# A change to a kernel

A Trainium2 kernel in raw Bass. Each change is traced through the code before it is run; then its result is given, and at the end why.

## The inputs

From the reference program:

~~~python
kernel_name = 'mk_seq_preln_d1_jaxref_r8_c0f7f3'
~~~

The reference program's inputs, by name, type and shape:

~~~text
L0_attn_x: float32 [4, 512, 128]
L0_attn_W_rvk: float32 [384, 128]
L0_attn_W_out: float32 [128, 128]
L0_attn_time_decay: float32 [128]
L0_attn_time_first: float32 [128]
L0_ffn_Wqkv: float32 [6, 128, 3072]
L0_ffn_q_scale: float32 [6, 64]
L0_ffn_k_scale: float32 [6, 64]
L0_ffn_Wo: float32 [6, 1024, 128]
L0_ffn_ln_g: float32 [6, 128]
L0_ffn_ln_b: float32 [6, 128]
L0_ffn_W1: float32 [6, 128, 682]
L0_ffn_b1: float32 [6, 682]
L0_ffn_W2: float32 [6, 341, 128]
L0_ffn_b2: float32 [6, 128]
~~~

## The kernel

This version passes the check below. Parts that the changes do not touch are left out, as marked.

~~~python
from contextlib import ExitStack
import numpy as np
import concourse.bass as bass
from concourse import mybir
F32 = mybir.dt.float32
F32R = mybir.dt.float32r
BF16 = mybir.dt.bfloat16
I32 = mybir.dt.int32
ALU = mybir.AluOpType
ACT = mybir.ActivationFunctionType
AX = mybir.AxisListType
P = 128
BATCH, SEQ = 4, 512
DEPTH, HEADS, DH, WINDOW = 6, 16, 64, 32
INNER = HEADS * DH
NBLK = SEQ // P
NWIN = P // WINDOW
ITEMS = DEPTH * BATCH
BLOCKS = ITEMS * NBLK
# ... lines 20 to 24 left out
PAIRS = HEADS // 2
DIM_INNER = int(P * 4 * 2 / 3)
HID = [P, P, DIM_INNER - 2 * P]
NHID = len(HID)
# ... lines 29 to 32 left out
def shape_constants():
    ident = np.eye(P, dtype=np.float32)
    center = (np.eye(P) - 1.0 / P).astype(np.float32)
    half = np.arange(0, DH, 2, dtype=np.float32)
    inv_freq = (1.0 / np.float32(10000.0) ** (half / np.float32(DH))).astype(np.float32)
    t = np.arange(SEQ, dtype=np.float32)
    freqs = t[:, None] * inv_freq[None, :]
    base = (half + np.float32(0.4 * DH)) / np.float32(1.4 * DH)
    power = (t - SEQ // 2) / np.float32(WINDOW // 2)
# ... lines 42 to 58 left out
    return {"ident": ident, "center": center, "rot": rot,
            "mask": np.ascontiguousarray(mask.astype(np.float32))}
def need(eng, sem, value, most=None):
    value = value if most is None else min(value, most)
    if value > 0:
        eng.wait_ge(sem, value)
# ... lines 65 to 72 left out
class SplitWeights:
    SLOTS = 8
    def __init__(self, sb, sem):
        self.raw = sb("w_raw", [P, 2, CHUNK])
        self.hi, self.lo = sb("w_hi", [P, self.SLOTS, CHUNK], F32R), sb("w_lo", [P, self.SLOTS, CHUNK], F32R)
# ... lines 78 to 82 left out
    def load(self, sp, w_qkv, layer, c):
        need(sp, self.raw_used, W_CHUNKS * layer + c - 1)
        columns = slice(WEIGHT_ORDER[c] * CHUNK, (WEIGHT_ORDER[c] + 1) * CHUNK)
        sp.dma_start(self.raw[:, c % 2, :], w_qkv[layer, :, columns]).then_inc(self.raw_loaded[c % 2], 16)
    def split(self, pool, layer, c):
        n = self.slot(layer, c)
        pool.wait_ge(self.raw_loaded[c % 2], 16 * (W_CHUNKS // 2) * layer + 16 * (c // 2 + 1))
        pool.tensor_scalar(self.hi[:, n, :], self.raw[:, c % 2, :], 1.0, 0.0, ALU.mult, ALU.add).then_inc(self.hi_ready, 1)
        pool.wait_ge(self.hi_ready, W_CHUNKS * layer + c + 1)
        pool.tensor_tensor(self.lo[:, n, :], self.raw[:, c % 2, :], self.hi[:, n, :].bitcast(F32),
                           ALU.subtract).then_inc(self.raw_used, 1)
# ... lines 94 to 98 left out
def load_rows(sp, qk_rows, q_scale, k_scale, layer, loaded):
    h = DH // 2
    for kind, src in ((0, q_scale), (2, k_scale)):
        rows, swap = qk_rows[:, layer % 2, kind, :], qk_rows[:, layer % 2, kind + 1, :]
        for dst, lo, hi in ((rows, 0, DH), (swap[:, 0:h], h, DH), (swap[:, h:DH], 0, h)):
            sp.dma_start(dst, src[layer:layer + 1, lo:hi].to_broadcast([P, hi - lo])).then_inc(loaded, 16)
def build(nc, x, w_rvk, w_out, time_decay, time_first, w_qkv, q_scale, k_scale, w_o, ln_g, ln_b,
          w_1, b_1, w_2, b_2, ident_in, center_in, rot_in, mask_in, out):
    x_res_dram = nc.dram_tensor("x_res_scratch", (P, BATCH, SEQ), F32, kind="Internal").ap()
    with ExitStack() as whole:
        def sb(name, shape, dt=F32, ctx=whole):
            return ctx.enter_context(nc.sbuf_tensor(name, shape, dt))
# ... lines 111 to 113 left out
        wide = whole.enter_context(nc.psum_tensor("wide", [P, 2, 512], F32))
        bank += [wide[:, 0, :], wide[:, 1, :]]
        ident = sb("ident", [P, P])
        center = sb("center", [P, P])
        mean_col = sb("mean_col", [P, 1])
        x_state = sb("x_state", [P, BATCH, SEQ])
# ... lines 120 to 126 left out
        time_mixing(nc, weights, w_qkv, bank, x, w_rvk, w_out, time_decay, time_first, q_scale, k_scale,
                    ln_g, ln_b, b_1, b_2, ident_in, center_in, rot_in, mask_in, ident, center,
                    mean_col, x_state, vecs, qk_rows, rot, mask_bf, ident_bf, x_res_dram)
        transformer(nc, bank, wide, weights, w_qkv, q_scale, k_scale, w_o, w_1, w_2, ident, center, mean_col, x_state, vecs,
                    qk_rows, rot, mask_bf, ident_bf, (B1_UP, B1_GATE, B2, LN_G, LN_B), x_res_dram, out)
def time_mixing(nc, weights, w_qkv, bank, x, w_rvk, w_out, time_decay, time_first, q_scale, k_scale,
                ln_g, ln_b, b_1, b_2, ident_in, center_in, rot_in, mask_in, ident, center,
# ... lines 134 to 136 left out
    with ExitStack() as ctx:
        def sb(name, shape, dt=F32):
            return ctx.enter_context(nc.sbuf_tensor("mix_" + name, shape, dt))
# ... lines 140 to 151 left out
        xn_t, x_t = sb("xn_t", [P, 2, SEQ]), sb("x_t", [P, BATCH, SEQ])
        k_s, v_s, er = sb("k_s", [P, 2, SEQ]), sb("v_s", [P, 2, SEQ]), sb("er", [P, 2, SEQ])
        pp, aa, bb = (sb(name, [P, 2, SEQ + 1]) for name in ("pp", "aa", "bb"))
        xd, yd, e1, e2, f1, f2, rwkv, x_res, xc, xsq = (sb(name, [P, 2, SEQ]) for name in (
            "xd", "yd", "e1", "e2", "f1", "f2", "rwkv", "x_res", "xc", "xsq"))
        e2v, f1a, f2v, f1b, num, den, rden = (sb(name, [P, SEQ]) for name in (
# ... lines 158 to 179 left out
        def _(sp):
# ... lines 181 to 184 left out
            sp.dma_start(ident[:], ident_in).then_inc(loaded_w, 16)
# ... lines 186 to 200 left out
            for part in range(2):
                for j in range(NHID):
                    lo, c = part * DIM_INNER + j * P, part * NHID + j
                    sp.dma_start(vec_rows[DEPTH * c:DEPTH * (c + 1), 0:HID[j]],
                                 b_1[:, lo:lo + HID[j]]).then_inc(loaded_v, 16)
# ... lines 206 to 215 left out
        def _(pool):
            seq = Chain(pool, pool_seq)
            def newton(b):
# ... lines 219 to 222 left out
                for n in range(3):
                    seq(pool.tensor_tensor(s, v_, y, ALU.mult))
                    seq(pool.tensor_tensor(s, s, y, ALU.mult))
                    seq(pool.tensor_scalar(s, s, -0.5, 1.5, ALU.mult, ALU.add))
# ... lines 227 to 238 left out
        def _(dve):
            seq = Chain(dve, dve_seq)
            def root(v_, y, s, w, signal=None):
                seq(dve.tensor_scalar(y.bitcast(I32), v_.bitcast(I32), -0.5, float(0x5F3759DF), ALU.mult, ALU.add))
                seq(dve.tensor_tensor(s, v_, y, ALU.mult))
                seq(dve.tensor_tensor(w, s, y, ALU.mult))
                seq(dve.scalar_tensor_tensor(s, w, -10.0 / 3.0, w, ALU.add, ALU.mult))
                seq(dve.scalar_tensor_tensor(y, s, 5.0, y, ALU.add, ALU.mult))
                seq(dve.tensor_tensor(s, v_, y, ALU.mult))
                seq(dve.scalar_tensor_tensor(w, s, -27.0 / 1024.0, y, ALU.mult, ALU.mult))
                last = dve.scalar_tensor_tensor(y, w, 9.0 / 16.0, y, ALU.add, ALU.mult)
# ... lines 250 to 253 left out
            def statistics(lo, hi):
                for j in range(lo, hi):
                    dve.bn_stats(stats[:, j, :], x_nat[:, j, :]).then_inc(dve_seq, 1)
                seq.count += hi - lo
                dve.wait_ge(dve_seq, seq.count)
                for j in range(lo, hi):
                    dve.bn_aggr(mv[:, j, :], stats[:, j, :]).then_inc(dve_seq, 1)
                seq.count += hi - lo
                dve.wait_ge(dve_seq, seq.count)
                seq(dve.tensor_scalar(var[:, lo:hi], mv[:, lo:hi, 1], EPS, None, ALU.add))
                root(var[:, lo:hi], rstd[:, lo:hi], root_s[:, lo:hi], root_w[:, lo:hi])
            def layer_norm(b):
                if not real(b):
                    return
                for j in range(b * NBLK, (b + 1) * NBLK):
                    dve.tensor_scalar(xn[:, j, :], x_nat[:, j, :], mv[:, j, 0:1],
                                      rstd[:, j:j + 1], ALU.subtract, ALU.mult).then_inc(xn_ready, 1)
            def scan_maximum(b):
# ... lines 272 to 275 left out
                dve.tensor_tensor_scan(pp[:, p, 1:], w_neg[:].to_broadcast([P, SEQ]), k_s[:, p],
                                       NEG_BIG, ALU.add, ALU.max).then_inc(pp_ready, 1)
                dve.wait_ge(pp_ready, b + 1)
                need(dve, e1_ready, b - 1)
                dve.scalar_tensor_tensor(xd[:, p], pp[:, p, 0:SEQ], w_neg[:], k_s[:, p], ALU.add,
                                         ALU.subtract).then_inc(xd_ready, 1)
                need(dve, f1_ready, b - 1)
                dve.scalar_tensor_tensor(yd[:, p], k_s[:, p], first[:], pp[:, p, 0:SEQ], ALU.add,
                                         ALU.subtract).then_inc(yd_ready, 1)
            def scan_state(b):
# ... lines 286 to 290 left out
                dve.tensor_tensor_scan(bb[:, p, 1:], e1[:, p], e2[:, p], 0.0, ALU.mult, ALU.add).then_inc(bb_ready, 1)
                dve.wait_ge(e2v_ready, b + 1)
                dve.tensor_tensor_scan(aa[:, p, 1:], e1[:, p], e2v[:], 0.0, ALU.mult, ALU.add).then_inc(aa_ready, 1)
            def weigh_output(b):
# ... lines 295 to 299 left out
                dve.tensor_tensor(f1b[:], f1[:, p], bb[:, p, 0:SEQ], ALU.mult).then_inc(f1b_ready, 1)
                dve.wait_ge(aa_ready, b + 1)
                dve.tensor_tensor(f1a[:], f1[:, p], aa[:, p, 0:SEQ], ALU.mult).then_inc(f1a_ready, 1)
                dve.wait_ge(f1b_ready, b + 1)
                dve.tensor_tensor(den[:], f1b[:], f2[:, p], ALU.add).then_inc(den_ready, 1)
                dve.wait_ge(f1a_ready, b + 1)
                dve.wait_ge(f2v_ready, b + 1)
                dve.tensor_tensor(num[:], f1a[:], f2v[:], ALU.add).then_inc(num_ready, 1)
                dve.wait_ge(er_ready, b + 1)
                dve.wait_ge(den_ready, b + 1)
                dve.scalar_tensor_tensor(den[:], er[:, p], 1.0, den[:], ALU.add, ALU.mult).then_inc(den2_ready, 1)
# ... lines 311 to 317 left out
            def residual(b):
# ... lines 319 to 325 left out
                dve.tensor_tensor(x_res[:, p], bank[5][:], x_t[:, b], ALU.add).then_inc(res_ready, 1)
            def seed(b):
# ... lines 328 to 332 left out
                seq(dve.tensor_scalar(var2[:, p], bank[7][:, 0:NBLK], EPS, None, ALU.add))
                dve.tensor_scalar(rstd2[:, p].bitcast(I32), var2[:, p].bitcast(I32), -0.5, float(0x5F3759DF),
                                  ALU.mult, ALU.add).then_inc(seeded, 1)
# ... lines 336 to 369 left out
            seq(dve.tensor_scalar(var2[:, p], bank[7][:, 0:NBLK], EPS, None, ALU.add))
# ... lines 371 to 374 left out
        def _(act):
            def take_x(b):
# ... lines 377 to 380 left out
                act.copy(xn_t[:, b % 2], bank[0][:]).then_inc(xt_evac, 1)
                act.wait_ge(xt_ready, 2 * b + 2)
                act.copy(x_t[:, b], bank[1][:]).then_inc(xt_evac, 1)
            def take_k(b):
# ... lines 385 to 388 left out
                act.copy(k_s[:, b % 2], bank[2][:]).then_inc(k_evac, 1)
            def take_vr(b):
# ... lines 391 to 394 left out
                act.copy(v_s[:, b % 2], bank[3][:]).then_inc(v_evac, 1)
# ... lines 396 to 418 left out
            def take_centred(b):
# ... lines 420 to 425 left out
                act.copy(xc[:, p], bank[6][:]).then_inc(cen_evac, 1)
# ... lines 427 to 429 left out
            act.copy(w_rvk_t[:].rearrange("p j c -> p (j c)"), bank[7][:, 0:3 * P]).then_inc(w_t_evac, 1)
# ... lines 431 to 438 left out
            act.copy(w_out_t[:], bank[7][:, 3 * P:4 * P]).then_inc(w_t_evac, 1)
            act.copy(ident_bf[:], ident[:]).then_inc(bf_ready, 1)
            act.wait_ge(loaded_t, 16 * N_TABLE_LOADS)
            act.copy(mask_bf[:].rearrange("p a c -> p (a c)"), mask_f[:].rearrange("p a c -> p (a c)")).then_inc(bf_ready, 1)
# ... lines 443 to 449 left out
            act.copy(vecs[:].rearrange("p c l -> p (c l)"), bank[1][:, 0:N_VEC]).then_inc(v_copied, 1)
# ... lines 451 to 454 left out
        def _(pe):
            def turn_x(b):
# ... lines 457 to 460 left out
                for j in range(NBLK):
                    mm = pe.transpose(bank[0][:, j * P:(j + 1) * P], xn[:, b * NBLK + j, :], ident[:])
# ... lines 463 to 465 left out
                for j in range(NBLK):
                    mm = pe.transpose(bank[1][:, j * P:(j + 1) * P], x_nat[:, b * NBLK + j, :], ident[:])
# ... lines 468 to 494 left out
            def widen(b):
# ... lines 496 to 499 left out
                for j in range(NBLK):
                    mm = pe.transpose(bank[6][:, j * P:(j + 1) * P],
                                      rstd2[:, b % 2, j:j + 1].to_broadcast([P, P]), ident[:])
                mm.then_inc(bc_ready, 1)
            pe.wait_ge(loaded_w, 32)
            for j in range(3):
                mm = pe.transpose(bank[7][:, j * P:(j + 1) * P], w_rvk_nat[:, j, :], ident[:])
            mm.then_inc(w_t_ready, 1)
            turn_x(0)
            pe.wait_ge(w_t_evac, 1)
            project(0)
            turn_x(1)
            project(1)
            pe.wait_ge(loaded_o, 32)
            pe.transpose(bank[7][:, 3 * P:4 * P], w_out_nat[:], ident[:]).then_inc(w_t_ready, 1)
            pe.wait_ge(w_t_evac, 2)
            for b in range(BATCH):
                turn_x(b + 2)
                project(b + 2)
                centre(b - 1)
                output(b)
                widen(b - 1)
            pe.wait_ge(xt_evac, 2 * BATCH)
            pe.wait_ge(loaded_v, 16 * (3 + 2 * NHID))
            pe.transpose(bank[1][:, 0:N_VEC], vec_rows[:], ident[0:N_VEC, 0:N_VEC]).then_inc(v_turned, 1)
            centre(BATCH - 1)
            widen(BATCH - 1)
def transformer(nc, bank, wide, weights, w_qkv, q_scale, k_scale, w_o, w_1, w_2, ident, center, mean_col, x_state, vecs, qk_rows,
                rot, mask_bf, ident_bf, vec_at, x_res_dram, out):
    B1_UP, B1_GATE, B2, LN_G, LN_B = vec_at
    V0, Q0, Q1, K0, K1, V1 = range(6)
    QK_OF = {Q0: 0, Q1: 1, K0: 2, K1: 3}
    TAIL_STEPS = 10
# ... lines 533 to 539 stand in the diff
            return ctx.enter_context(nc.sbuf_tensor(name, shape, dt))
        def sem(name):
# ... lines 542 to 548 stand in the diff
        qk_sin = sb("qk_sin", [P, SINES, CHUNK])
        squares = sb("squares", [P, 2, CHUNK])
        norm2, root_t, root_w = (sb(name, [P, NORMS + NBLK]) for name in ("norm2", "root_t", "root_w"))
        rnorm = sb("rnorm", [P, 2, NORMS + NBLK])
        q_t = sb("q_t", [P, PAIRS, P])
        k_t = sb("k_t", [P, PAIRS, PAD + SEQ])
        v = sb("v", [P, NBLK, 2, HEADS, DH + 1])
        probs = sb("probs", [P, 2, 2, 512])
        row_max = sb("row_max", [P, 2, HPC])
        p_t = sb("p_t", [P, 2, 4, P])
        row_sum = sb("row_sum", [P, 2, 2, 4])
        o = sb("o", [P, 2, 2, 4, DH])
        o_t = sb("o_t", [P, 2, PAIRS, P])
        w_o_s = sb("w_o_s", [P, 2, PAIRS, P])
        w_2_s = sb("w_2_s", [P, NHID, P])
        w_1_hi, w_1_lo = sb("w_1_hi", [P, 2 * NHID, P], F32R), sb("w_1_lo", [P, 2 * NHID, P], F32R)
        xn_hi, xn_lo = sb("xn_hi", [P, SEQ], F32R), sb("xn_lo", [P, SEQ], F32R)
        x1, xs2, hidden = sb("x1", [P, 2, SEQ]), sb("xs2", [P, SEQ]), sb("hidden", [P, NHID, SEQ])
        xc = xn = sb("xc_xn", [P, SEQ])
        xsq = gated = sb("xsq_gated", [P, SEQ])
        x_res, o_nat = weights.raw[:, 0, :], weights.raw[:, 1, :].rearrange("p (j c) -> p j c", c=P)
        x_res_loaded, x1_full, out_turned, out_taken = sem("x_res_loaded"), sem("x1_full"), sem("out_turned"), sem("out_taken")
        out_stored = sem("out_stored")
        w_o_loaded, w_1_loaded, w_2_loaded = sem("w_o_loaded"), sem("w_1_loaded"), sem("w_2_loaded")
        w_1_rounded, w_1_split, rows_loaded, xn_copied = sem("w_1_rounded"), sem("w_1_split"), sem("rows_loaded"), sem("xn_copied")
        v_moved = sems("v_moved", NBLK)
        projected, qk_turned, scored, p_turned = sems("projected", 6), sems("qk_turned", 4), sem("scored"), sems("p_turned", 2)
        weighed, o_turned, wo_done = sems("weighed", 2), sems("o_turned", 2), sem("wo_done")
        centred, var_done, rstd_wide = sem("centred"), sem("var_done"), sem("rstd_wide")
        gate_ready, up_ready, y_ready = sem("gate_ready"), sem("up_ready"), sem("y_ready")
# ... lines 579 to 582 left out
        dve_seq, constants_ready = sem("dve_seq"), sem("constants_ready")
        v_taken, squared, qk_taken = sems("v_taken", 2), sems("squared", 4), sems("qk_taken", 4)
        exp_done, p_taken, o_taken = sems("exp_done", 2), sems("p_taken", 2), sems("o_taken", 2)
        xs_copied, xs2_ready, cen_taken = sem("xs_copied"), sem("xs2_ready"), sem("cen_taken")
        xn_ready, gelu_done = sem("xn_ready"), sem("gelu_done")
        added, normed, xs_ready = sems("added", 4), sems("normed", 4), sem("xs_ready")
        raw_used, tables_ready = weights.raw_used, weights.tables_ready
        def live(g):
            return 0 <= g < BLOCKS
# ... lines 592 to 597 left out
        def batch_slot(item):
            return x_state[:, item % BATCH, :]
        def root_count(g):
            return g + 1 if live(g) else BLOCKS + 1
# ... lines 602 to 605 left out
        def _(sp):
            def move_v(g):
# ... lines 608 to 612 left out
                sp.dma_start(v[PAD:P, t, 0, :, :], v[0:P - PAD, t, 1, :, :]).then_inc(v_moved[t], 16)
                if t > 0:
                    sp.dma_start(v[0:PAD, t, 0, :, :], v[P - PAD:P, t - 1, 1, :, :]).then_inc(v_moved[t], 16)
# ... lines 616 to 638 left out
            load_w_o(0)
            load_w_2(0)
            for step in range(STEPS):
                item, t = divmod(step, NBLK)
                layer = layer_of(item + 1)
                if (item + 1) % BATCH == 0 and layer < DEPTH and t >= NBLK - 2:
                    if t == NBLK - 2:
                        load_w_o(layer)
                    if t == NBLK - 1:
                        weights.load(sp, w_qkv, layer, 4)
                move_v(step)
                if (item + 1) % BATCH == 0 and layer < DEPTH and t == NBLK - 1:
                    weights.load(sp, w_qkv, layer, 5)
                if item % BATCH == 0 and item < ITEMS and t == 2:
                    load_w_1(layer_of(item))
                    if layer_of(item) + 1 < DEPTH:
                        load_rows(sp, qk_rows, q_scale, k_scale, layer_of(item) + 1, rows_loaded)
                if item % BATCH == 2 and layer_of(item) + 1 < DEPTH and t == 0:
                    sp.wait_ge(w_1_split, 4 * (layer_of(item) + 1))
                    for c in range(2):
                        weights.load(sp, w_qkv, layer_of(item) + 1, c)
                if item % BATCH == 3 and layer_of(item) + 1 < DEPTH and t == 1:
                    for c in range(2, 4):
                        weights.load(sp, w_qkv, layer_of(item) + 1, c)
                if t == 2:
                    load_x_res(item - 1)
                    store(item - 2)
                if item % BATCH == 1 and 1 <= layer_of(item) < DEPTH and t == 2:
                    load_w_2(layer_of(item))
            sp.wait_ge(out_stored, 16 * BATCH)
        @block.gpsimd
        def _(pool):
# ... lines 671 to 680 stand in the diff
                pool.wait_ge(rotated[c], g + 1)
                pool.tensor_tensor(qk[:, g % 2, c, :], qk[:, g % 2, c, :], qk_sin[:, (QK_CHUNKS * g + c) % SINES, :], ALU.add).then_inc(added[c], 1)
            def normalise(g, c):
                if not live(g):
                    return
                pool.wait_ge(rooted, g + 1)
                pool.wait_ge(added[c], g + 1)
                view = qk[:, g % 2, c, :].rearrange("p (h d) -> p h d", d=DH)
                pool.tensor_tensor(view, view, rnorm[:, g % 2, c * HPC:(c + 1) * HPC].unsqueeze(2)
                                   .to_broadcast([P, HPC, DH]), ALU.mult).then_inc(normed[c], 1)
            def split_xn(m):
                if not real(m):
                    return
                pool.wait_ge(xn_copied, 2 * (m + 1))
                pool.tensor_tensor(xn_lo[:], xn[:], xn_hi[:].bitcast(F32), ALU.subtract).then_inc(xn_ready, 1)
            def add_first_residual(m):
                if not last(m):
                    return
                b = m % BATCH
                pool.wait_ge(x_res_loaded, 16 * (b + 1))
                pool.wait_ge(xs2_ready, 2 * (m + 1))
                pool.tensor_tensor(x1[:, m % 2, :], x1[:, m % 2, :], x_res, ALU.add).then_inc(x1_full, 1)
            split_tokens(0, 0)
            split_tokens(0, 1)
            for step in range(STEPS):
                item, t = divmod(step, NBLK)
                layer = layer_of(item)
                middle = item % BATCH == 2 and layer + 1 < DEPTH
                ending = item % BATCH == BATCH - 1 and layer + 1 < DEPTH and t == NBLK - 1
                opening = item % BATCH == 0 and 0 < layer < DEPTH and t == 0
                def split_w_1(layer, part):
                    raw = weights.raw[:].rearrange("p a c -> p (a c)")[:, part * DIM_INNER:(part + 1) * DIM_INNER]
                    whole, j = (NHID - 1) * P, part * NHID
                    pieces = ((raw[:, 0:whole].rearrange("p (j c) -> p j c", c=P), slice(j, j + NHID - 1), slice(0, P)),
                              (raw[:, whole:].unsqueeze(1), slice(j + NHID - 1, j + NHID), slice(0, DIM_INNER - whole)))
                    pool.wait_ge(w_1_loaded, 16 * (layer + 1))
                    need(pool, up_ready, NHID * BATCH * layer)
                    for n, (src, tiles, cols) in enumerate(pieces):
                        count = 4 * layer + 2 * part + n + 1
                        pool.tensor_scalar(w_1_hi[:, tiles, cols], src, 1.0, 0.0, ALU.mult, ALU.add).then_inc(w_1_rounded, 1)
                        pool.wait_ge(w_1_rounded, count)
                        pool.tensor_tensor(w_1_lo[:, tiles, cols], src, w_1_hi[:, tiles, cols].bitcast(F32),
                                           ALU.subtract).then_inc(w_1_split, 1)
                def split_weights(layer, c):
                    if c < 2:
                        need(pool, projected[K1 + c], BATCH * NBLK * (layer - 1))
                    else:
                        pool.wait_ge(projected[c - 2], BATCH * NBLK * layer)
                    weights.split(pool, layer, c)
                normalise(step - 1, 3)
                add(step - 1, 2)
                if opening:
                    split_weights(layer, K1)
                normalise(step - 1, 0)
                if item % BATCH == 1 and item < ITEMS and t >= 2:
                    split_w_1(layer, t - 2)
                if ending:
                    split_weights(layer + 1, Q1)
                add(step, 0)
                if opening:
                    split_weights(layer, V1)
                normalise(step - 1, 2)
                if t == 0:
                    split_xn(item - 2)
                add(step, 1)
                if ending:
                    split_weights(layer + 1, K0)
                if t == NBLK - 1:
                    split_tokens(item + 1, 0)
                if t == 0 and item > 0:
                    split_tokens(item, 1)
                normalise(step - 1, 1)
                if t == 0:
                    add_first_residual(item - 2)
                add(step, 3)
                if middle and t == 0:
                    pool.wait_ge(rows_loaded, 16 * 6 * (layer + 1))
                    weights.make_tables(pool, layer + 1, qk_rows, rot)
                if middle and t in (2, 3):
                    split_weights(layer + 1, t - 2)
# ... lines 761 to 768 stand in the diff
            dve.memset(v[:, :, 1, :, DH:DH + 1], 1.0).then_inc(constants_ready, 1)
            dve.wait_ge(constants_ready, N_CONST)
            def rotate(g, c):
                if not live(g):
                    return
                item, t = divmod(g, NBLK)
                layer, kind, src = layer_of(item), 2 * (c // 2), bank_of(Q0 + c)
                if t == 0:
                    dve.wait_ge(tables_ready, 4 * (layer + 1))
                def table(k):
                    return tables[:, layer % 2, k, t, :]
                dve.wait_ge(projected[Q0 + c], g + 1)
                need(dve, qk_turned[c], g - 1)
                dve.tensor_tensor(qk[:, g % 2, c, :].rearrange("p (h d) -> p h d", d=DH),
                                  src[:].rearrange("p (h d) -> p h d", d=DH),
                                  table(kind).unsqueeze(1).to_broadcast([P, HPC, DH]),
                                  ALU.mult).then_inc(dve_seq, 1)
                seq.count += 1
                old = QK_CHUNKS * g + c - SINES
                need(dve, added[old % QK_CHUNKS], old // QK_CHUNKS + 1)
                dve.tensor_tensor(
                    qk_sin[:, (old + SINES) % SINES, :].rearrange("p (h a d) -> p h a d", a=2, d=DH // 2),
                    src[:].rearrange("p (h a d) -> p h a d", a=2, d=DH // 2)[:, :, ::-1, :],
                    table(kind + 1).rearrange("p (a d) -> p a d", a=2).unsqueeze(1)
                    .to_broadcast([P, HPC, 2, DH // 2]), ALU.mult).then_inc(rotated[c], 1)
            def sum_squares(g, c):
                if not live(g):
                    return
                dve.wait_ge(squared[c], g + 1)
                dve.tensor_reduce(norm2[:, c * HPC:(c + 1) * HPC],
                                  squares[:, c % 2, :].rearrange("p (h d) -> p h d", d=DH),
                                  AX.X, ALU.add).then_inc(summed[c], 1)
            def root(g):
# ... lines 802 to 805 left out
                cols = slice(0 if live(g) else NORMS, NORMS + NBLK if with_var else NORMS)
                x, y = norm2[:, cols], rnorm[:, g % 2, cols]
                s, w = root_t[:, cols], root_w[:, cols]
# ... lines 809 to 815 left out
                seq(dve.tensor_scalar(y.bitcast(I32), x.bitcast(I32), -0.5, float(0x5F3759DF), ALU.mult, ALU.add))
                seq(dve.tensor_tensor(s, x, y, ALU.mult))
                seq(dve.tensor_tensor(w, s, y, ALU.mult))
                seq(dve.scalar_tensor_tensor(s, w, -10.0 / 3.0, w, ALU.add, ALU.mult))
                seq(dve.scalar_tensor_tensor(y, s, 5.0, y, ALU.add, ALU.mult))
                seq(dve.tensor_tensor(s, x, y, ALU.mult))
                seq(dve.scalar_tensor_tensor(w, s, -27.0 / 1024.0, y, ALU.mult, ALU.mult))
                dve.scalar_tensor_tensor(y, w, 9.0 / 16.0, y, ALU.add, ALU.mult).then_inc(rooted, 1)
# ... lines 824 to 829 left out
            def shift(g, r):
# ... lines 831 to 834 left out
                dve.tensor_tensor(probs[:, g % 2, r, :].rearrange("p (s k) -> p s k", k=2 * WINDOW),
                                  bank[4 + r][:].rearrange("p (s k) -> p s k", k=2 * WINDOW),
                                  row_max[:, r, :].unsqueeze(2).to_broadcast([P, HPC, 2 * WINDOW]),
                                  ALU.subtract).then_inc(shifted[r], 1)
            def normalise(g, m):
                if not live(g):
                    return
                sums = wide[:, :, 0:4 * (DH + 1)].rearrange("p w (s d) -> p w s d", d=DH + 1)
                dve.wait_ge(weighed[m], 2 * (g + 1))
                dve.reciprocal(row_sum[:, m, :, :].unsqueeze(3), sums[:, :, :, DH:DH + 1]).then_inc(inverted[m], 1)
                dve.wait_ge(inverted[m], g + 1)
                need(dve, o_turned[m], g)
                dve.tensor_tensor(o[:, m, :, :, :], sums[:, :, :, 0:DH],
                                  row_sum[:, m, :, :].unsqueeze(3).to_broadcast([P, 2, 4, DH]),
                                  ALU.mult).then_inc(o_normed[m], 1)
            def residual(g):
# ... lines 851 to 853 left out
                cols = slice(P * t, P * (t + 1))
                dve.wait_ge(wo_done, g + 1)
                dve.tensor_tensor(x1[:, item % 2, cols], bank[4][:, 0:P], batch_slot(item)[:, cols],
                                  ALU.add).then_inc(x1_done, 1)
            def take_var(m):
# ... lines 859 to 861 left out
                dve.tensor_scalar(norm2[:, NORMS:], bank[4][:, 0:NBLK], EPS, None, ALU.add).then_inc(var_taken, 1)
# ... lines 863 to 870 left out
            def gate(m, j):
# ... lines 872 to 877 left out
                dve.scalar_tensor_tensor(hidden[0:n, j, :], bank[4][0:n, :],
                                         vecs[0:n, B1_UP + j, layer_of(m):layer_of(m) + 1],
                                         gated[0:n, :], ALU.add, ALU.mult).then_inc(hidden_ready, 1)
            def finish_item(m):
# ... lines 882 to 887 left out
                dve.scalar_tensor_tensor(batch_slot(m), bank[5][:], vecs[:, B2, layer_of(m):layer_of(m) + 1],
                                         x1[:, m % 2, :], ALU.add, ALU.add).then_inc(x2_done, 1)
# ... lines 890 to 895 left out
                if t == 0:
                    scale_xn(item - 2)
                if t == 1:
                    gate(item - 2, 2)
                normalise(step - 3, 1)
                rotate(step, 1)
                maximum(step - 2, 0)
                maximum(step - 2, 1)
                shift(step - 2, 0)
                sum_squares(step, 0)
                shift(step - 2, 1)
                rotate(step, 2)
                residual(step - 3)
                sum_squares(step, 1)
                rotate(step, 3)
                if t == 0:
                    gate(item - 2, 0)
                if t == 3:
                    take_var(item - 1)
                sum_squares(step, 2)
                if t == 1:
                    finish_item(item - 2)
                sum_squares(step, 3)
                normalise(step - 2, 0)
        @block.scalar
        def _(act):
            half = P // 2
            def shift_tokens(item, part):
                if not real(item):
# ... lines 925 to 938 stand in the diff
                item, t = divmod(g, NBLK)
                c = (V0, V1)[n]
                act.wait_ge(projected[c], g + 1)
                need(act, weighed[1], 2 * (g - NBLK + 1))
                if item > 0 and t + 1 < NBLK:
                    act.wait_ge(v_moved[t + 1], 32 * item)
                act.copy(v[:, t, 1, n * HPC:(n + 1) * HPC, 0:DH],
                         bank_of(c)[:].rearrange("p (h d) -> p h d", d=DH)).then_inc(v_taken[n], 1)
            def square(g, c):
                if not live(g):
                    return
                act.wait_ge(rotated[c], g + 1)
                need(act, summed[(c + 2) % 4], g + 1 if c >= 2 else g)
                act.activation(squares[:, c % 2, :], bank_of(Q0 + c)[:], ACT.Square).then_inc(squared[c], 1)
            def take_qk(g, c):
                if not live(g):
                    return
                t = g % NBLK
                act.wait_ge(qk_turned[c], g + 1)
                need(act, scored, 2 * g)
                pairs = slice(4 * (c % 2), 4 * (c % 2) + 4)
                dst = q_t[:, pairs, :] if c < 2 else k_t[:, pairs, PAD + P * t:PAD + P * (t + 1)]
                act.copy(dst, bank[2 + c % 2][:].rearrange("p (h d) -> p h d", d=P)).then_inc(qk_taken[c], 1)
            def exponentiate(g, r):
                if not live(g):
                    return
                act.wait_ge(shifted[r], g + 1)
                act.activation(probs[:, g % 2, r, :], probs[:, g % 2, r, :], ACT.Exp, scale=QK_SCALE).then_inc(exp_done[r], 1)
            def take_probs(g, r):
# ... lines 968 to 971 left out
                act.copy(p_t[:, r, :, :], bank[2 + r][:].rearrange("p (s q) -> p s q", q=P)).then_inc(p_taken[r], 1)
            def take_o(g, m):
# ... lines 974 to 978 left out
                act.copy(dst[:, :, m, :, :],
                         bank[2 + m][:].rearrange("p (w a q) -> p w a q", w=2, q=WINDOW)).then_inc(o_taken[m], 1)
            def shift_tail(m):
# ... lines 982 to 985 left out
                act.copy(xs2[0:half, :], x1[0:half, m % 2, :]).then_inc(xs2_ready, 1)
                act.copy(xs2[half:P, 1:SEQ], x1[half:P, m % 2, 0:SEQ - 1]).then_inc(xs2_ready, 1)
            def take_centred(m):
# ... lines 989 to 994 left out
                act.copy(xc[:], bank[5][:]).then_inc(cen_taken, 1)
# ... lines 996 to 1013 left out
            def take_out(m):
# ... lines 1015 to 1019 left out
                act.copy(o_nat.rearrange("p j c -> p (j c)"), bank[5][:]).then_inc(out_taken, 1)
            act.wait_ge(constants_ready, N_CONST)
# ... lines 1022 to 1036 left out
                if t == 0:
                    bias_xn(item - 2)
                if t == 3:
                    take_centred(item - 1)
                square(step, 0)
                take_o(step - 3, 0)
                square(step, 1)
                take_o(step - 3, 1)
                exponentiate(step - 2, 0)
                take_qk(step - 1, 3)
                exponentiate(step - 2, 1)
                if t == 0 and item > 0:
                    shift_tokens(item, 1)
                square(step, 2)
                take_probs(step - 2, 0)
                take_probs(step - 2, 1)
                if t == 2:
                    take_out(item - 2)
                if t == 0:
                    gelu(item - 2, 0)
                square(step, 3)
                take_qk(step - 1, 2)
                take_v(step, 1)
        @block.tensor
        def _(pe):
            def project(g, c):
                if not live(g):
                    return
                item, t = divmod(g, NBLK)
# ... lines 1066 to 1072 stand in the diff
                    need(pe, squared[3], g)
                if c == Q0:
                    need(pe, v_taken[1], g)
                if c == Q1:
                    pe.wait_ge(v_taken[0], g + 1)
                if c >= K0:
                    pe.wait_ge(squared[c - 2 - Q0], g + 1)
                l_hi, l_lo = xs_hi[:, P * t:P * (t + 1)], xs_lo[:, P * t:P * (t + 1)]
                n = weights.slot(layer_of(item), c)
                pe.matmul(bank_of(c)[:], l_hi, w_hi[:, n, :], start=True, stop=False)
                pe.matmul(bank_of(c)[:], l_hi, w_lo[:, n, :], start=False, stop=False)
                pe.matmul(bank_of(c)[:], l_lo, w_hi[:, n, :], start=False, stop=True).then_inc(projected[c], 1)
            def turn_qk(g, c, before, value):
                if not live(g):
                    return
                pe.wait_ge(normed[c], g + 1)
                need(pe, before, value)
                for j in range(4):
                    mm = pe.transpose(bank[2 + c % 2][:, j * P:(j + 1) * P],
                                      qk[:, g % 2, c, j * P:(j + 1) * P], ident[:])
                mm.then_inc(qk_turned[c], 1)
            def score(g, step):
                if not live(g):
                    return
                item, t = divmod(step, NBLK)
                for c in range(QK_CHUNKS):
                    pe.wait_ge(qk_taken[c], g + 1)
                need(pe, x1_done, g - 1)
                need(pe, shifted[0], g)
# ... lines 1102 to 1115 left out
                for s in range(2):
                    for place in range(NWIN):
                        w = 2 * (place % 2) + place // 2
                        col = (NWIN * s + place) * 2 * WINDOW
                        for h in range(4):
                            pair = 4 * s + h
                            for r in range(2):
                                row = slice(DH * r, DH * (r + 1))
                                mm = pe.matmul(bank[4 + r][WINDOW * h:WINDOW * (h + 1), col:col + 2 * WINDOW],
                                               q_t[row, pair, WINDOW * w:WINDOW * (w + 1)],
                                               k_t[row, pair, tok + WINDOW * w:tok + WINDOW * w + 2 * WINDOW],
# ... lines 1127 to 1129 left out
            def turn_probs(g, r):
# ... lines 1131 to 1135 left out
                else:
                    need(pe, qk_taken[3], g + 2, BLOCKS)
                    if g + 2 > BLOCKS:
                        need(pe, o_taken[1], g)
                for j in range(4):
                    mm = pe.transpose(bank[2 + r][:, j * P:(j + 1) * P], probs[:, g % 2, r, j * P:(j + 1) * P], ident[:])
                mm.then_inc(p_turned[r], 1)
            def weigh(g, m):
                if not live(g):
                    return
                item, t = divmod(g, NBLK)
                if m == 0:
                    pe.wait_ge(p_taken[0], g + 1)
                    pe.wait_ge(p_taken[1], g + 1)
                    pe.wait_ge(v_moved[t], (16 if t == 0 else 32) * (item + 1))
                    need(pe, o_normed[1], g)
                else:
                    pe.wait_ge(o_normed[0], g + 1)
                for s in range(2):
                    for r in range(2):
                        quad = 2 * s + r
                        for h in range(4):
                            for w in range(2):
                                row = slice(2 * WINDOW * w, 2 * WINDOW * (w + 1))
                                mm = pe.matmul(wide[WINDOW * h:WINDOW * (h + 1), w, quad * (DH + 1):(quad + 1) * (DH + 1)],
                                               p_t[row, r, 2 * s + m, WINDOW * h:WINDOW * (h + 1)],
                                               v[row, t, m, 8 * s + 2 * h + r, :], start=True, stop=True)
                                if quad == 3 and h == 3:
                                    mm.then_inc(weighed[m], 1)
            def turn_o(g, m):
# ... lines 1166 to 1168 left out
                need(pe, qk_taken[m], g + 2, BLOCKS)
                if g + 2 > BLOCKS:
                    pe.wait_ge(p_taken[m], g + 1)
                for w in range(2):
                    for s in range(2):
                        mm = pe.transpose(bank[2 + m][:, (2 * w + s) * P:(2 * w + s + 1) * P],
                                          o[:, m, w, 2 * s:2 * s + 2, :].rearrange("p r d -> p (r d)"), ident[:])
                mm.then_inc(o_turned[m], 1)
            def merge_heads(g):
# ... lines 1178 to 1183 left out
                need(pe, shifted[0], g + 2, BLOCKS)
# ... lines 1185 to 1189 left out
            def centre(m):
# ... lines 1191 to 1193 left out
                need(pe, shifted[1], NBLK * (m + 1) + 1, BLOCKS)
                need(pe, x2_done, m, ITEMS)
                need(pe, out_taken, m - (ITEMS - BATCH), BATCH)
                pe.matmul(bank[5][:], center[:], xs2[:], start=True, stop=True).then_inc(centred, 1)
            def variance(m):
# ... lines 1199 to 1201 left out
                need(pe, x1_done, NBLK * (m + 1) + 1, BLOCKS)
# ... lines 1203 to 1205 left out
            def widen_rstd(m):
# ... lines 1207 to 1210 left out
                for j in range(NBLK):
                    mm = pe.transpose(bank[4][:, j * P:(j + 1) * P],
                                      rnorm[:, g % 2, NORMS + j:NORMS + j + 1].to_broadcast([P, P]), ident[:])
                mm.then_inc(rstd_wide, 1)
            def expand(m, j):
                if not real(m):
                    return
                if j == 0:
                    pe.wait_ge(w_1_split, 4 * (layer_of(m) + 1))
                    pe.wait_ge(xn_ready, m + 1)
                    need(pe, shifted[1], NBLK * (m + 2) - 1, BLOCKS)
                    need(pe, x1_done, NBLK * (m + 2) - 2, BLOCKS)
                else:
                    pe.wait_ge(hidden_ready, NHID * m + j)
                for dst, tile, signal in ((bank[5], NHID + j, gate_ready), (bank[4], j, up_ready)):
                    pe.matmul(dst[:], w_1_hi[:, tile, :], xn_hi[:], start=True, stop=False)
                    pe.matmul(dst[:], w_1_lo[:, tile, :], xn_hi[:], start=False, stop=False)
                    pe.matmul(dst[:], w_1_hi[:, tile, :], xn_lo[:], start=False, stop=True).then_inc(signal, 1)
            def contract(m):
                if not real(m):
                    return
                pe.wait_ge(w_2_loaded, 32 * (layer_of(m) + 1))
                pe.wait_ge(hidden_ready, NHID * (m + 1))
                need(pe, shifted[1], NBLK * (m + 2), BLOCKS)
                for j in range(NHID):
                    n = HID[j]
                    mm = pe.matmul(bank[5][:], w_2_s[0:n, j, :], hidden[0:n, j, :], start=(j == 0), stop=(j == NHID - 1))
                mm.then_inc(y_ready, 1)
            def turn_out(m):
                if not last(m):
                    return
                pe.wait_ge(x2_done, m + 1)
                need(pe, shifted[1], NBLK * (m + 2) + 1, BLOCKS)
                for j in range(NBLK):
                    mm = pe.transpose(bank[5][:, j * P:(j + 1) * P], batch_slot(m)[:, j * P:(j + 1) * P], ident[:])
# ... lines 1246 to 1262 stand in the diff
                project(step, K0)
                project(step, K1)
                turn_qk(step - 1, 3, o_taken[1], step - 2)
                merge_heads(step - 3)
                if t == 1:
                    contract(item - 2)
                turn_probs(step - 2, 0)
                turn_probs(step - 2, 1)
                if t == 0:
                    expand(item - 2, 0)
                if t == 2:
                    turn_out(item - 2)
                if t == 3:
                    variance(item - 1)
                project(step, V1)
                turn_qk(step - 1, 2, p_taken[0], step - 1)
                weigh(step - 2, 0)
                turn_qk(step - 1, 1, p_taken[1], step - 1)
                if t == 0:
                    expand(item - 2, 1)
_INS = ["L0_attn_x", "L0_attn_W_rvk", "L0_attn_W_out", "L0_attn_time_decay", "L0_attn_time_first",
        "L0_ffn_Wqkv", "L0_ffn_q_scale", "L0_ffn_k_scale", "L0_ffn_Wo", "L0_ffn_ln_g", "L0_ffn_ln_b",
        "L0_ffn_W1", "L0_ffn_b1", "L0_ffn_W2", "L0_ffn_b2"]
def kernel(**inputs):
    import numpy as _np
    import concourse.bacc as _bacc
    from concourse import mybir as _mybir
    from concourse.bass_utils import run_bass_kernel_spmd as _run
    nc = _bacc.Bacc("TRN2", target_bir_lowering=False, num_devices=1)
# ... lines 1292 to 1298 left out
    args.append(nc.dram_tensor("out_0", (BATCH, SEQ, P), F32, kind="ExternalOutput").ap())
# ... lines 1300 to 1302 left out
~~~

## The check

Each version is built for the chip and then run in the instruction-level simulator with its race detector on. The run must end, and the outputs must be finite and agree with the reference within bounds. A version can fail by a data race, a semaphore race, a deadlock, NaN or inf, wrong values, a read of memory that it has not written, or a refusal by the build. The simulator fills memory that was never written with NaN and refuses most reads of bytes that still belong to an earlier tile.

## Change 1, to the kernel above

~~~diff
--- before.py
+++ after.py
@@ -533,7 +533,7 @@
     STEPS = BLOCKS + TAIL_STEPS
     PAD = WINDOW
     NORMS = QK_CHUNKS * HPC
-    N_CONST = 9
+    N_CONST = 10
     SINES = 3
     with ExitStack() as ctx:
         def sb(name, shape, dt=F32):
@@ -542,7 +542,6 @@
             return ctx.enter_context(nc.semaphore(name))
         def sems(name, n):
             return [sem(f"{name}{i}") for i in range(n)]
-        xs = sb("xs", [P, SEQ])
         xs_hi, xs_lo = sb("xs_hi", [P, SEQ], F32R), sb("xs_lo", [P, SEQ], F32R)
         w_hi, w_lo, tables = weights.hi, weights.lo, weights.tables
         qk = sb("qk", [P, 2, QK_CHUNKS, CHUNK])
@@ -671,10 +670,14 @@
             def split_tokens(item, part):
                 if not real(item):
                     return
-                cols = slice(part * SEQ // 2, (part + 1) * SEQ // 2)
-                pool.wait_ge(xs_copied, 3 * (2 * item + part + 1))
-                pool.tensor_tensor(xs_lo[:, cols], xs[:, cols],
-                                   xs_hi[:, cols].bitcast(F32), ALU.subtract).then_inc(xs_ready, 1)
+                xb, half = batch_slot(item), P // 2
+                lo, hi = part * SEQ // 2, (part + 1) * SEQ // 2
+                lo1 = max(lo, 1)
+                pool.wait_ge(xs_copied, 2 * (2 * item + part + 1))
+                pool.tensor_tensor(xs_lo[0:half, lo:hi], xb[0:half, lo:hi],
+                                   xs_hi[0:half, lo:hi].bitcast(F32), ALU.subtract).then_inc(xs_ready, 1)
+                pool.tensor_tensor(xs_lo[half:P, lo1:hi], xb[half:P, lo1 - 1:hi - 1],
+                                   xs_hi[half:P, lo1:hi].bitcast(F32), ALU.subtract).then_inc(xs_ready, 1)
             def add(g, c):
                 if not live(g):
                     return
@@ -761,8 +764,10 @@
         @block.vector
         def _(dve):
             seq = Chain(dve, dve_seq)
-            for z in (xs[:, 0:1], k_t[:, :, 0:PAD], xs2[:, 0:1], v[0:PAD, 0, 0, :, :]):
+            for z in (k_t[:, :, 0:PAD], xs2[:, 0:1], v[0:PAD, 0, 0, :, :]):
                 dve.memset(z, 0.0).then_inc(constants_ready, 1)
+            for z in (xs_hi, xs_lo):
+                dve.tensor_scalar(z[:, 0:1], ident[:, 0:1], 0.0, 0.0, ALU.mult, ALU.add).then_inc(constants_ready, 1)
             for z in (w_1_hi, w_1_lo):
                 for j in (NHID - 1, 2 * NHID - 1):
                     dve.tensor_scalar(z[:, j, HID[-1]:P], ident[:, HID[-1]:P], 0.0, 0.0, ALU.mult, ALU.add).then_inc(constants_ready, 1)
@@ -925,14 +930,12 @@
                     return
                 xb = batch_slot(item)
                 lo, hi = part * SEQ // 2, (part + 1) * SEQ // 2
-                before, lo1 = 3 * (2 * item + part), max(lo, 1)
+                lo1 = max(lo, 1)
                 need(act, x2_done, item - BATCH + 1)
-                need(act, xs_ready, 2 * (item - 1) + part + 1)
-                act.copy(xs[0:half, lo:hi], xb[0:half, lo:hi]).then_inc(xs_copied, 1)
-                act.copy(xs[half:P, lo1:hi], xb[half:P, lo1 - 1:hi - 1]).then_inc(xs_copied, 1)
-                act.wait_ge(xs_copied, before + 2)
+                need(act, xs_ready, 2 * (2 * (item - 1) + part + 1))
                 need(act, projected[V1], NBLK * (item - 1) + 2 * part + 2)
-                act.copy(xs_hi[:, lo:hi], xs[:, lo:hi]).then_inc(xs_copied, 1)
+                act.copy(xs_hi[0:half, lo:hi], xb[0:half, lo:hi]).then_inc(xs_copied, 1)
+                act.copy(xs_hi[half:P, lo1:hi], xb[half:P, lo1 - 1:hi - 1]).then_inc(xs_copied, 1)
             def take_v(g, n):
                 if not live(g):
                     return
@@ -1066,7 +1069,7 @@
                 if t == 0:
                     pe.wait_ge(raw_used, W_CHUNKS * layer_of(item) + c + 1)
                 if t % 2 == 0 and c == 0:
-                    pe.wait_ge(xs_ready, 2 * item + t // 2 + 1)
+                    pe.wait_ge(xs_ready, 2 * (2 * item + t // 2 + 1))
                     if g == 0:
                         pe.wait_ge(constants_ready, N_CONST)
                 if c == V0:
@@ -1246,17 +1249,17 @@
                 mm.then_inc(out_turned, 1)
             for step in range(STEPS):
                 item, t = divmod(step, NBLK)
+                turn_qk(step - 2, 0, qk_taken[2], step - 1)
                 project(step, V0)
                 project(step, Q0)
-                turn_qk(step - 2, 0, qk_taken[2], step - 1)
                 if t == 1:
                     expand(item - 2, 2)
                 if t == 3:
                     centre(item - 1)
+                weigh(step - 3, 1)
                 project(step, Q1)
                 if t == 0:
                     widen_rstd(item - 2)
-                weigh(step - 3, 1)
                 turn_o(step - 3, 0)
                 score(step - 2, step)
                 turn_o(step - 3, 1)
~~~

### Trace

**Step 1. The hunks.**
1. `N_CONST` 9 → 10; semaphore `constants_ready`.
2. Buffer `xs` removed.
3. Pool `split_tokens`: reads `x_state` directly in two partition halves, writes `xs_lo`; `xs_copied` target 3 → 2 per part; `xs_ready` gets 2 per part.
4. DVE: the memset of `xs[:, 0:1]` is dropped; column 0 of `xs_hi` and `xs_lo` is zeroed on all 128 partitions.
5. ACT `shift_tokens`: two copies straight into `xs_hi`; the third copy and `act.wait_ge(xs_copied, before + 2)` are removed; the `xs_ready` target is doubled.
6. PE `project`: the `xs_ready` target is doubled.
7. PE loop: `turn_qk(step - 2, 0)` moves before `project(step, V0)`; `weigh(step - 3, 1)` moves before `project(step, Q1)`; banks 2 and `wide`.

**Step 2. `constants_ready`.** Before: 4 memsets + 4 `w_1` pads + 1 for `v` = 9. After: 3 + 2 + 4 + 1 = 10, equal to `N_CONST`. All waits ask for the full count, so no subset meets them.

**Step 3. Column 0.** DVE writes `xs_hi[:, 0:1]` and `xs_lo[:, 0:1]`. ACT rewrites `xs_hi[0:64, 0]` in `shift_tokens(0, 0)`. `act.wait_ge(constants_ready, N_CONST)` stands before the printed loop of ACT; the call `shift_tokens(0, 0)` itself lies in lines 1022 to 1036, left out, which follow that wait.

Does anything order Pool's write of `xs_lo[0:64, 0]` after the DVE zeroing? Pool waits `xs_copied >= 2`, raised by two ACT copies issued after ACT's wait on all 10 constants. The order passes through ACT.

Partitions 64..127 of column 0 are never rewritten, since `lo1 = max(lo, 1)`, so they stay zero for every item, matching the old `xs[64:128, 0] = 0`. PE reads them after `constants_ready >= N_CONST` at `g == 0`.

The zeroing uses `tensor_scalar` from `ident` into an F32R tile, the form of the `w_1_hi` pads on the next lines; `ident` is finite, so 0·x + 0 = 0.

**Step 4. `xs_copied` and `xs_ready` counts.**

| item, part | Pool waits `xs_copied` | `xs_ready` after | ACT waits `xs_ready` | PE waits |
|---|---|---|---|---|
| 0, 0 | 2 | 2 | −2, skipped | 2 (t=0) |
| 0, 1 | 4 | 4 | 0, skipped | 4 (t=2) |
| 1, 0 | 6 | 6 | 2 | 6 |
| 12, 1 | 52 | 52 | 48 | 52 |
| 23, 1 | 96 | 96 | 92 | 96 |

Totals are 24 × 4 = 96 on both. Can an even target be met by a different mix of increments? With the removed self-wait, ACT issues copies of (0,0) and (0,1) with no wait between. Each semaphore has one incrementing engine, and the Trainium skill, "PSUM — Partial Sum Buffer", gives the ScalarE and GpSimd queues as strict FIFO with the increment firing on the instruction's completion. The old code also let copies 4 and 5 issue while Pool waited for 3, on the same single-engine counter, so the removed wait guarded only the read of `xs` by the third copy, which is gone.

**Step 5. Values and operands.** `xs_hi[64:128, lo1:hi]` receives `xb[64:128, lo1-1:hi-1]`; Pool subtracts it from the same `xb` slice. Shapes: part 0 is 64 × 255, part 1 is 64 × 256 with source columns 255..510. Both inputs and the output of each Pool instruction start at one partition (0 or 64), all in SBUF. The two Pool instructions write disjoint partitions and neither reads the other's output. The result `hi + lo` equals the old one.

**Step 6. Pool's new read of `x_state`.** This is the riskiest access. Read after write: `finish_item(item - 4)` writes the slot; ACT has `need(act, x2_done, item - BATCH + 1)` before its copies, and Pool waits on those copies. For items 0..3 the slot is written in `time_mixing`, and Pool again follows ACT's reads of it.

Write after read: `finish_item(m)` overwrites `batch_slot(m)` after `contract(m)` raises `y_ready` at step 4(m+2)+1 (its waits are in lines 882 to 887, left out; it reads `bank[5]`). PE earlier waited `xs_ready >= 2(2m+2)` in `project(4m+2, V0)`, which covers all four Pool reads of item m. That sequencer wait precedes `contract(m)` in PE's stream, so the overwrite follows the reads.

**Step 7. Overwrites of `xs_hi` and `xs_lo`.** ACT keeps `need(projected[V1], 4(item-1) + 2·part + 2)`: for item 1, part 0 this is 2, blocks 0 and 1, the last readers of columns 0..255. It also waits for Pool's reads of `xs_hi` from the previous item (table). Pool's write of `xs_lo` follows ACT's copies, hence also that `projected[V1]`.

**Step 8. `turn_qk(step - 2, 0)` first.** At step s it needs `normed[0] >= s-1` and `qk_taken[2] >= s-1`. Pool's `normalise(s-2, 0)` is in Pool step s−1, behind `add(s-2, 2)` and `rooted >= s-1`, which depend on projections of block s−2. At an opening step `split_weights(layer, K1)` needs `projected[K0] >= 16·layer`, from PE's step before. ACT's `take_qk(s-2, 2)` ends ACT step s−1 and needs `turn_qk(s-2, 2)` of PE step s−1; the preceding `square(s-1, 3)` needs `project(s-1, K1)`. No dependency reaches `project(s, V0)` or `project(s, Q0)`.

Bank 2: the previous writer is `turn_qk(s-2, 2)`, evacuated by exactly that `qk_taken[2]`. The projections passed over write `bank_of(...)`, whose body is left out, and carry their own waits. At s = 0 and 1 the call is not live; at s = 97 it serves g = 95 with target 96, the final count.

**Step 9. `weigh(step - 3, 1)` before `project(step, Q1)`.** It waits `o_normed[0] >= s-2`, raised by `normalise(step - 2, 0)`, the last call of DVE step s−1. That DVE step depends on PE steps up to s−1 only, `weigh(s-3, 0)`, the projections, `contract` and `variance` among them. Even `expand(item-2, 1)` ends PE step s−1. No cycle forms.

Which waits did `weigh` pass before and not now? `v_taken[0] >= g+1` and, at t = 0, that on `raw_used` in `project(Q1)`, and those of `widen_rstd` (bank 4). `weigh(g, 1)` reads `v[row, t, 1]` of block g = s−3 and `p_t`, and writes `wide`. Block s−3's `v` was covered by `v_taken[0] >= s-2` at step s−3 and `need(v_taken[1], g)` at step s−2; `p_taken` was waited in `weigh(g, 0)`. At s = 98, g = 95: `v_moved[3]` in `weigh(95, 0)` is the cover for `v_taken[1]`, unchanged, since `project(98, Q1)` was never live. `take_v(s, 0)` writes block slot s mod 4, not (s−3) mod 4.

Do `project(Q1)` and `widen_rstd` now run while DVE reads `wide`? Those matmuls in `project(K0)` already followed `weigh`; `wide` is written only by `weigh` in the printed transformer lines. `weighed[1]` arrives earlier, which only loosens its waiters, `take_v` and DVE `normalise(s-3, 1)` among them; the `o_turned[1] >= g` wait of the latter remains.

**Step 10. Weighing.** Counts agree at the first, middle and last items, the values are unchanged, space shrinks by 2 KiB per partition, and both PE moves depend only on earlier steps. The riskiest access is Pool's read of `x_state`, closed by `pe.wait_ge(xs_ready, 2 * (2 * item + t // 2 + 1))` ahead of `contract`; next is the zeroing of `xs_lo[:, 0:1]`, closed through ACT's `constants_ready` wait. The residual risk is a race in the omitted lines. The version is forecast to pass.

Verdict before the run: it passes the check (chance of passing: 82 in 100).

### Result

The version failed with a data race.

~~~text
RaceCondition: Serialization hazard (Pool instruction with Q7 core 0 reading SBUF partitions 64-79 then Pool instruction with Q7 core 4 reading SBUF partitions 64-79): the earlier instruction is Pool instruction #61 and engine Pool is only synchronized with Pool instructions through #59 when the current instruction issues; two Q7 cores both reading, or both writing, the same 16 SBUF partitions at the same time can corrupt data and hang the Pool engine (seen on trn2 hardware). Make the Pool engine wait for the earlier instruction's completion before it issues the current one.
Earlier instruction:
I-1338 :  PL TensorTensor out=[dt.float32r@xs_lo_set+33024:[[512, 64], [1, 256]]] in=[dt.float32@x_state_set+131327:[[2048, 64], [1, 256]], dt.float32@xs_hi_set+33024:[[512, 64], [1, 256]]] op=AluOpType.subtract  update:S[xs_ready]++1
Current instruction:
I-1340 :  PL TensorTensor wait:S[rotated0]>=1 out=[dt.float32@qk_set:[[4096, 128], [1, 512]]] in=[dt.float32@qk_set:[[4096, 128], [1, 512]], dt.float32@qk_sin_set:[[1536, 128], [1, 512]]] op=AluOpType.add  update:S[added0]++1
~~~

## Trying a fix

The message sets Pool instruction #61, I-1338, against I-1340. I-1338 is the upper-half subtraction of `split_tokens(0, 1)`: 64 partitions from 64, 256 columns. The Q7 cores count from its start partition, so core 0 reads partitions 64-79. I-1340 is `add(0, 0)` over 128 partitions, where core 4 reads them. Its wait `rotated0 >= 1` passes back through `projected[Q0]` to PE's `xs_ready >= 2`, the two subtractions of part 0, hence only #59. The change set this off by starting `xs_lo[half:P, lo1:hi]` at 64; step 5 checked only disjoint writes. The same slip faces backwards: a full-width Pool instruction may still run on core 4 when the upper half starts. A repair that keeps the two halves on Pool must complete Pool's work before and after that instruction. Pool's own `xs_ready` counts do both without restoring `xs`.

~~~diff
--- before.py
+++ after.py
@@ -677,6 +677,8 @@
                 pool.tensor_tensor(xs_lo[0:half, lo:hi], xb[0:half, lo:hi],
                                    xs_hi[0:half, lo:hi].bitcast(F32), ALU.subtract).then_inc(xs_ready, 1)
+                pool.wait_ge(xs_ready, 2 * (2 * item + part) + 1)
                 pool.tensor_tensor(xs_lo[half:P, lo1:hi], xb[half:P, lo1 - 1:hi - 1],
                                    xs_hi[half:P, lo1:hi].bitcast(F32), ALU.subtract).then_inc(xs_ready, 1)
+                pool.wait_ge(xs_ready, 2 * (2 * item + part + 1))
             def add(g, c):
                 if not live(g):
~~~

The waits ask for 1 and 2 in the first part and 95 and 96 in the last, each raised by the Pool instruction just issued, so they cannot deadlock. The first completes the lower half and the work queued before it; the second completes the upper half before `add` or any later full-width instruction. No count or buffer changes. The remaining risk is a second fault, hidden so far, in the moved PE calls or in left-out lines. Chance of passing: 87 in 100.

The patched version passed the check.

The run shows the reported pair closed; the second wait is the one that stands between its two instructions, and the first guards the backward case, which no message reports. No second fault shows in the simulator; the patched version was not run on a chip. The patch cures the fault. It gives up Pool's overlap of the upper half with the lower half and with the next instruction. No run tested the wait between the halves alone. "step 5 checked only disjoint writes" is false: it also says "neither reads the other's output" and checks start partitions. No other printed Pool compute line starts above partition 0.

## Why change 1 failed

The deciding rule comes from the message: two Q7 cores must not both read, or both write, the same 16 partitions at once, whether or not the bytes overlap. In a Pool compute instruction the cores are counted from the operand's start partition.

The kernel before the change ran one 128-partition subtraction in `split_tokens`, so each partition kept its core.

The message reports corruption and hangs on trn2. The Trainium skill, "GPSIMD Engine Reference", says consecutive Pool instructions are no barrier between cores.

The trace in hindsight. Step 5 stopped short; its sentence is true but does not cover the fault: "The two Pool instructions write disjoint partitions and neither reads the other's output." It compared the two new instructions with each other and by bytes. No step looked for a shared partition between them and the Pool instruction that follows, `add(0, 0)` in the reported pair.

Step 4 took "strict FIFO" for the GpSimd queue as a whole and closed on the old code's behaviour; the order holds per Q7 core, not across cores. Step 10 ranked the `x_state` read riskiest only for its overwrite and its order after the write, and it placed the residual race in the omitted lines, although both racing instructions are printed. The counts in steps 2, 4 and 6 recount correctly and hold for the patched version too, whose waits add no increment.

Step 8 misnames a semaphore: `split_weights(layer, K1)` waits on `projected[c - 2]`, which is `projected[Q1]` and not `projected[K0]`. It also says that `take_qk(s-2, 2)` ends the ACT step, where `take_v(step, 1)` comes last. Neither slip changes its conclusion.

To carry over. When Pool compute operands start at different partitions, as when a 128-partition instruction is split into partition ranges, count the cores of each from its start and list the Pool instructions before and after. Where two different cores would both read, or both write, the same 16 partitions, look for a wait that orders the two instructions, even where they share no bytes. Follow any indirect wait back to the exact count it guarantees.
